# A change to a kernel

A Trainium2 kernel in Tile. Each change is traced through the code before it is run; then its result is given, and at the end why.

## The inputs

From the reference program:

~~~python
kernel_name = 'mk_prb_d1_jaxref_r2_1632b0'
~~~

The reference program's inputs, by name, type and shape:

~~~text
L0_attn_x: float32 [8, 1024, 512]
L0_attn_wq: float32 [512, 16, 32]
L0_attn_wk: float32 [512, 16, 32]
L0_attn_wv: float32 [512, 16, 32]
L0_attn_wo: float32 [512, 512]
L0_attn_omega: float32 [128, 32]
L0_attn_ln1_g: float32 [512]
L0_attn_ln1_b: float32 [512]
L0_attn_w1: float32 [512, 2048]
L0_attn_b1: float32 [2048]
L0_attn_w2: float32 [2048, 512]
L0_attn_b2: float32 [512]
L0_attn_ln2_g: float32 [512]
L0_attn_ln2_b: float32 [512]
L0_ffn_W_r: float32 [512, 512]
L0_ffn_W_k: float32 [512, 512]
L0_ffn_W_v: float32 [512, 512]
L0_ffn_mu_r: float32 [512]
L0_ffn_mu_k: float32 [512]
~~~

## The kernel

This version passes the check below. Lines that stand in the diff are not repeated here, as marked.

~~~python
import math
from contextlib import ExitStack
import concourse.bass as bass
import concourse.tile as tile
from concourse import mybir
from concourse.masks import make_identity
from concourse._compat import with_exitstack
F32 = mybir.dt.float32
F16 = mybir.dt.float16
I32 = mybir.dt.int32
AF = mybir.ActivationFunctionType
ALU = mybir.AluOpType
AX = mybir.AxisListType
PSUM = bass.MemoryType.PSUM
DRAM = bass.MemoryType.DRAM
NB, S, D = 8, 1024, 512
H, HK, M = 16, 32, 128
# ... lines 18 to 23 stand in the diff
SV = 16.0
SU = 16.0
SG = 16.0
SKA = 4.0
KSC = 32.0 ** -0.25
EPSP = 0.375
LNA = math.log(EPSP / (1e-6 * 128.0 ** 0.5))
# ... lines 31 to 36 stand in the diff
    nc = tc.nc
    const = ctx.enter_context(tc.tile_pool(name="const", bufs=1))
    dram = ctx.enter_context(tc.tile_pool(name="dram", bufs=1, space=DRAM))
    ident = const.tile([128, 128], F32)
    make_identity(nc, ident)
    ident16 = const.tile([128, 128], F16)
    nc.vector.tensor_copy(ident16, ident)
    xn_d = [dram.tile([128, D], F32, name=f"xnd{i}") for i in range(NB * 8)]
    at_d = [dram.tile([128, D], F32, name=f"atd{i}") for i in range(NB * 8)]
    ff_d = [dram.tile([128, D], F32, name=f"ffd{i}") for i in range(NB * 8)]
    def split_w(pool, dst_h, dst_l, src, scale=SW, tag="e"):
        st = pool.tile([128, 512], F32, name="wst", tag=tag, bufs=4 if tag == "e" else 3)
# ... lines 49 to 55 stand in the diff
        mv = sm([128, n, 2], "mv")
        for i, t in enumerate(ts):
            st = pool.tile([128, 6], F32, name="bst" + tag, tag="bst" + tag)
            nc.vector.bn_stats(st, t)
            nc.vector.bn_aggr(mv[:, i, :], st)
        v = sm([128, n], "va")
        nc.vector.tensor_scalar(v, mv[:, :, 1], eps, None, ALU.add)
        y = sm([128, n], "rs")
        yi = y.bitcast(I32)
# ... lines 65 to 86 stand in the diff
        nc.gpsimd.memset(ones16, 1.0)
        o3 = sp.tile([96, 128], F32, tag="e", bufs=4, name="o3")
        nc.sync.dma_start(out=o3, in_=om3)
        omf = sp.tile([96, 128], F16, tag="e", bufs=4, name="omf")
        nc.scalar.activation(omf, o3, AF.Copy, scale=SU)
        oml = sp.tile([96, 128], F16, tag="e", bufs=4, name="oml")
        nc.vector.scalar_tensor_tensor(oml, o3, SU, omf, ALU.mult, ALU.subtract)
        oms = wp.tile([99, 128], F16)
        nc.gpsimd.memset(oms[96:99, :], -SU * SU)
        nc.vector.tensor_copy(oms[0:64, :], omf[0:64, :])
        nc.vector.tensor_copy(oms[64:96, :], oml[64:96, :])
        ee = wp.tile([96, 32], F16)
        nc.vector.memset(ee[64:96, :], 0.0)
        nc.vector.tensor_copy(ee[0:32, :], ident16[0:32, 0:32])
        nc.vector.tensor_copy(ee[32:64, :], ident16[32:64, 32:64])
        mur = wp.tile([128, 4], F32)
        nc.sync.dma_start(out=mur, in_=mu_r)
        muk = wp.tile([128, 4], F32)
        nc.sync.dma_start(out=muk, in_=mu_k)
        W = {}
# ... lines 107 to 118 stand in the diff
        kst = {}
        qst = {}
        kvp = {}
        kvz = {}
        ots = {}
        def L(b, j):
# ... lines 125 to 158 stand in the diff
                for a, w in ((0, 0), (0, 1), (1, 0)):
                    nc.tensor.matmul(
                        ps, sel_s(stat[a], c), sel_m(mov[w], c), start=(n == 0), stop=(n == 11)
                    )
# ... lines 163 to 174 stand in the diff
            nc.vector.scalar_tensor_tensor(v[:, :, 33:65], p3, sc, v[:, :, 0:32], ALU.mult, ALU.subtract)
        def proj_a(kind, b, u):
            blk, g = divmod(u, NG)
# ... lines 178 to 190 stand in the diff
            ud = stk[kind, b, u]
            sk = st([99, 4, BLK], F16, "sk" + kind, 3 if kind == "q" else 2)
            for r, z in ((0, 0), (32, 1), (64, 0)):
                nc.sync.dma_start(
                    out=sk[r:r + 32, :, :], in_=ud[:, z, :].rearrange("(j k) t -> k j t", j=4)
                )
            stk[kind, b, u] = sk
        def half_sq(kind, sk):
            ub = ptr.tile([128, 4, 4, 32], F32, name="ub", tag="tr")
            for t in range(4):
                for h in range(4):
                    nc.tensor.matmul(
                        ub[:, t, h, :], sk[0:96, h, t * 128:(t + 1) * 128], ee, start=True, stop=True
                    )
            sqs = st([128, 16, 32], F32, "e", 4)
            nc.scalar.activation(sqs, ub.rearrange("p t h k -> p (t h) k"), AF.Square, scale=1.0 / SU)
            sq = st([128, 16], F32, "sq")
            nc.vector.tensor_reduce(sq, sqs, AX.X, ALU.add)
            return sq
        def proj_tok(sk, t):
            pj = ppj.tile([128, 4, 128], F32, name="pj", tag="pj")
            for h in range(4):
                nc.tensor.matmul(
                    pj[:, h, :], sk[0:96, h, t * 128:(t + 1) * 128], oms[0:96, :], start=True, stop=True
                )
            return pj
        def KB(b, u):
            sk = stk["k", b, u]
            sq = half_sq("k", sk)
            nsq = st([128, 16], F32, "nsq", 1)
# ... lines 221 to 226 stand in the diff
                bi = st([128, 4], F32, "bik", 4)
                nc.vector.scalar_tensor_tensor(
                    bi, mx, -1.0 / (SU * SU), nsq[:, t * 4:t * 4 + 4], ALU.mult, ALU.add
                )
                e = st([128, 4, 128], F32, "e", 4)
                for h in range(4):
                    nc.scalar.activation(
                        e[:, h, :], pj[:, h, :], AF.Exp, bias=bi[:, h:h + 1], scale=1.0 / (SU * SU)
                    )
                nc.vector.tensor_scalar(e, e, EPSP, None, ALU.add)
                eh = st([128, 4, 128], F16, "ekh", 4)
                if t < KH_ACT:
                    nc.scalar.copy(eh, e)
                else:
                    nc.vector.tensor_copy(eh, e)
                el = st([128, 4, 128], F16, "ekl", 4)
                nc.gpsimd.tensor_tensor(el, e, eh, ALU.subtract)
                kst[b, u].append((eh, el))
        def KC(b, u):
# ... lines 246 to 251 stand in the diff
                    hh = g * 4 + h
                    nc.tensor.matmul(
                        ac[:, h, :], eh[:, h, :], v[:, hh, :], start=(t == 0 and h == 0), stop=False,
                        skip_group_check=True,
                    )
                    nc.tensor.matmul(
                        ac[:, h, 0:33], el[:, h, :], v[:, hh, 0:33], start=False,
                        stop=(t == 3 and h == 3), skip_group_check=True,
                    )
            if blk == 0:
                kp = st([128, 4, 65], F32, f"kvp{g}", 1)
                nc.vector.tensor_copy(kp, ac)
                kvp[b, g] = kp
            else:
                kp = kvp[b, g]
                kt = st([128, 4, 65], F32, "kvt", 1)
                nc.vector.tensor_tensor(kt, kp, ac, ALU.add)
                nc.gpsimd.tensor_tensor(kt[:, :, 0:32], kt[:, :, 0:32], kt[:, :, 33:65], ALU.add)
                z = st([128, 4, 66], F16, f"kvz{g}", 1)
                nc.vector.tensor_scalar(z[:, :, 0:33], kt[:, :, 0:33], SKV, None, ALU.mult)
                kr = st([128, 4, 33], F32, "kvr", 1)
                nc.vector.scalar_tensor_tensor(
# ... lines 274 to 279 stand in the diff
                nc.scalar.activation(ep, sm[:, :, 33:66], AF.Copy, scale=EPSP / L11)
                nc.vector.scalar_tensor_tensor(ep, sm[:, :, 0:33], EPSP, ep, ALU.mult, ALU.add)
                kvz[b, g] = (z, ep)
        def QB(b, u):
            sk = stk["q", b, u]
# ... lines 285 to 290 stand in the diff
            nc.vector.tensor_scalar(c0, mx, 1.0 / (SU * SU), None, ALU.mult)
            c1 = st([128, 4, 4], F32, "c1", 1)
            nc.vector.scalar_tensor_tensor(
                c1, sq.rearrange("p (t h) -> p t h", t=4), 0.5, c0, ALU.mult, ALU.add
            )
            cc = st([128, 4, 3, 4], F16, "cc")
            nc.vector.tensor_copy(cc[:, :, 0, :], c1)
            c2 = st([128, 4, 4], F32, "c2", 1)
# ... lines 299 to 304 stand in the diff
            ct = st([12, BLK], F16, "ct", 1)
            nc.scalar.copy(ct, tp.rearrange("p t k -> p (t k)"))
            cd = dram.tile([12, BLK], F16, name="cd", tag="cd", bufs=4)
            nc.sync.dma_start(out=cd, in_=ct)
            nc.sync.dma_start(out=sk[96:99, :, :], in_=cd.rearrange("(a h) t -> a h t", h=4))
        def QC(b, u):
# ... lines 311 to 317 stand in the diff
                eh = st([128, BLK], F16, "eqh", 6)
                if h < QH_ACT:
                    nc.scalar.copy(eh, e)
                else:
                    nc.vector.tensor_copy(eh, e)
                el = st([128, BLK], F16, "eql", 6)
                nc.gpsimd.tensor_tensor(el, e, eh, ALU.subtract)
                r.append((eh, el))
            qst[b, u] = r
# ... lines 327 to 334 stand in the diff
                    eh, el = qst[b, u][h]
                    nc.tensor.matmul(
                        ac[:, h, :], eh[:, tt], z[:, h, :], start=True, stop=False, skip_group_check=True
                    )
                    nc.tensor.matmul(
                        ac[:, h, 0:33], el[:, tt], z[:, h, 0:33], start=False, stop=True,
                        skip_group_check=True,
                    )
                nm = st([128, 4, 33], F32, "nm", 2)
                nc.vector.scalar_tensor_tensor(nm, ac[:, :, 33:66], 1.0 / L11, ep, ALU.mult, ALU.add)
# ... lines 345 to 374 stand in the diff
        mixd = {}
        kact = {}
# ... lines 377 to 388 stand in the diff
                nc.gpsimd.tensor_tensor(df, xs[:, 1:HB + 1], xs[:, 0:HB], ALU.subtract)
                for nm, mu in (("k", muk), ("r", mur)):
                    xm = st([128, HB], F32, "xm", 2)
                    nc.vector.scalar_tensor_tensor(xm, df, mu[:, c:c + 1], xs[:, 0:HB], ALU.mult, ALU.add)
                    mh, ml = res[nm]
                    nc.scalar.copy(mh[:, c, :], xm)
                    nc.vector.tensor_tensor(ml[:, c, :], xm, mh[:, c, :], ALU.subtract)
            mixd[b, hb] = res
# ... lines 397 to 402 stand in the diff
                    mm3(ps[:, e, :], W["fk"], mixd[b, hb]["k"], lambda t, c: t[:, c, ds], lambda t, c: t[:, c, :])
                kr = st([128, 2, HB], F32, "kr", 1)
                nc.scalar.activation(kr, ps, AF.Relu, scale=SKA ** 0.5 / (SX * SW))
                nc.gpsimd.tensor_tensor(kr, kr, kr, ALU.mult)
                ks = slice(d2 * 2, d2 * 2 + 2)
                nc.scalar.copy(kh[:, ks, :], kr)
                nc.vector.tensor_tensor(kl[:, ks, :], kr, kh[:, ks, :], ALU.subtract)
        def ffn_r(b, j):
            hb, t = divmod(j, 2)
            ps = pmm.tile([128, 512], F32, name="psr", tag="mm")
            tt = slice(t * 128, (t + 1) * 128)
            mm3(ps, mixd[b, hb]["r"], W["fr"], lambda a, c: a[:, c, tt], lambda a, c: a[:, c, :])
            r = st([128, 512], F32, "rsg", 2)
            nc.scalar.activation(r, ps, AF.Tanh, scale=0.5 / (SX * SW))
            rr[b, j] = r
        def ffn_o(b, j):
            hb, t = divmod(j, 2)
            ps = pmm.tile([128, 512], F32, name="psf", tag="mm")
            tt = slice(t * 128, (t + 1) * 128)
            mm3(ps, kact[b, hb], W["fv"], lambda a, c: a[:, c, tt], lambda a, c: a[:, c, :])
            r = rr[b, j]
# ... lines 424 to 498 stand in the diff
                for a, w in ((0, 0), (0, 1), (1, 0)):
                    nc.tensor.matmul(
                        ps, sel_s(stat[a], c), sel_m(mov[w], c), start=(n == 0), stop=(n == 11)
# ... lines 502 to 549 stand in the diff
                nc.tensor.matmul(a, gh[:, tt], w2l[:, fc, :], start=False, stop=False)
                nc.tensor.matmul(a, gl[:, tt], w2h[:, fc, :], start=False, stop=(fc == 15))
        def fin(n):
            ys = [x1s[n][t][0] for t in range(4)]
            for t in range(4):
                nc.vector.scalar_tensor_tensor(
                    ys[t], accs[n, t], 1.0 / (SG * SW), ys[t], ALU.mult, ALU.add
                )
            for t, (mean, rs) in enumerate(ln_stats(sp, ys, 1e-6, "F")):
                i = n * 4 + t
# ... lines 560 to 568 stand in the diff
                nc.vector.tensor_tensor(y, y, xi, ALU.add)
                nc.sync.dma_start(out=out[i * 128:(i + 1) * 128, :], in_=y)
        for t in range(4):
            pre(0, t)
        for n in range(NBK):
            for fc in range(17):
                if fc < 16:
                    mlp1(n, fc)
                if fc >= 1:
                    mlp2(n, fc - 1)
                if 6 <= fc < 10 and n + 1 < NBK:
                    pre(n + 1, fc - 6)
            fin(n)
_INS = [
    "x", "wq", "wk", "wv", "wo", "om3", "ln1_g", "ln1_b", "w1", "b1", "w2", "b2",
    "ln2_g", "ln2_b", "wr", "wkk", "wvv", "mu_r", "mu_k",
]
def kernel(**inputs):
    import numpy as np
    import concourse.bacc as bacc
    from concourse.bass_utils import run_bass_kernel_spmd
    a = {k: np.asarray(v) for k, v in inputs.items()}
    A = lambda n: a["L0_attn_" + n]
    Fn = lambda n: a["L0_ffn_" + n]
    data = {
        "x": A("x").reshape(NB * S, D),
        "wq": A("wq").reshape(D, D),
        "wk": A("wk").reshape(D, D),
        "wv": A("wv").reshape(D, D),
        "wo": A("wo"),
        "om3": np.concatenate([A("omega").T] * 3, axis=0),
        "ln1_g": A("ln1_g"),
        "ln1_b": A("ln1_b"),
        "w1": A("w1"),
        "b1": A("b1").reshape(16, 128).T,
        "w2": A("w2"),
        "b2": A("b2"),
        "ln2_g": A("ln2_g"),
        "ln2_b": A("ln2_b"),
        "wr": Fn("W_r").T,
        "wkk": Fn("W_k").T,
        "wvv": Fn("W_v").T,
        "mu_r": Fn("mu_r").reshape(4, 128).T,
        "mu_k": Fn("mu_k").reshape(4, 128).T,
    }
    nc = bacc.Bacc("TRN2", target_bir_lowering=False, num_devices=1)
    arrays, args = {}, []
    for name in _INS:
        v = np.ascontiguousarray(data[name])
        arrays[f"in_{name}"] = v
        args.append(
# ... lines 620 to 626 stand in the diff
~~~

## The check

Each version is built for the chip and then run in the instruction-level simulator with its race detector on. The run must end, and the outputs must be finite and agree with the reference within bounds. A version can fail by a data race, a semaphore race, a deadlock, NaN or inf, wrong values, a read of memory that it has not written, or a refusal by the build. The simulator fills memory that was never written with NaN and refuses most reads of bytes that still belong to an earlier tile. Tile gives a tile its slot at its first write; tiles of one tag take their slots in the order in which the code first writes them, while other ready work may be reordered; a deadlock over slots is found when the kernel is built.

## Change 1, to the kernel above

~~~diff
--- before.py
+++ after.py
@@ -18,6 +18,7 @@
 FF = 2048
 NG = 4
 BLK = 512
+XO = 16
 NBK = NB * S // BLK
 SX = 4.0
 SW = 256.0
@@ -31,6 +32,23 @@
 SKV = 2.0 ** -2 / (2.0 ** 15 * SV)
 L11 = 2.0 ** 11
 KH_ACT, QH_ACT = 2, 4
+EARLY = {
+    "v", "skk", "ekh", "ekl", "kvp0", "kvp1", "kvp2", "kvp3", "kvt", "kvr", "xt", "mxk", "bik", "nsq",
+}
+LOW = {"xb", "mhk", "mlk", "mhr", "mlr", "kh", "kl", "rsg", "xs", "df", "xm", "kr", "skq"}
+FD0, FDEF = 56, 8
+LANES = {
+    "L": (0.0, 0.2),
+    "big": (0.0, 0.13),
+    "QB": (0.0, 0.1),
+    "KB": (0.06, 0.17),
+    "QC": (0.5, 0.13),
+    "KC": (0.04, 0.17),
+    "QD": (0.02, 0.17),
+    "QE": (0.5, 0.2),
+    "pl": (0.9, 0.02),
+    "mix": (0.03, 0.17),
+}
 @with_exitstack
 def block_kernel(ctx, tc, x, wq, wk, wv, wo, om3, ln1_g, ln1_b, w1, b1, w2, b2,
                  ln2_g, ln2_b, wr, wkk, wvv, mu_r, mu_k, out):
@@ -49,7 +67,7 @@
         nc.sync.dma_start(out=st, in_=src)
         nc.scalar.activation(dst_h, st, AF.Copy, scale=scale)
         nc.vector.scalar_tensor_tensor(dst_l, st, scale, dst_h, ALU.mult, ALU.subtract)
-    def ln_stats(pool, ts, eps, tag):
+    def ln_stats(pool, ts, eps, tag, scale=1.0):
         n = len(ts)
         def sm(shape, nm, dt=F32):
             return pool.tile(shape, dt, name=nm + tag, tag=nm + tag)
@@ -65,22 +83,50 @@
         nc.vector.tensor_scalar(yi, v.bitcast(I32), 1, None, ALU.logical_shift_right)
         nc.vector.tensor_scalar(yi, yi, -1, 0x5F3759DF, ALU.mult, ALU.add)
         w = sm([128, n], "nw")
-        for _ in range(3):
+        for f in (1.0, 1.0, scale):
             nc.vector.tensor_tensor(w, v, y, ALU.mult)
             nc.vector.tensor_tensor(w, w, y, ALU.mult)
-            nc.vector.tensor_scalar(w, w, -0.5, 1.5, ALU.mult, ALU.add)
+            nc.vector.tensor_scalar(w, w, -0.5 * f, 1.5 * f, ALU.mult, ALU.add)
             nc.vector.tensor_tensor(y, y, w, ALU.mult)
         return [(mv[:, i, 0:1], y[:, i:i + 1]) for i in range(n)]
+    bctx = ctx.enter_context(ExitStack())
+    def load_mlp(pool, w1h, w1l, w2h, w2l):
+        def stage():
+            return pool.tile([128, 512], F32, name="wst", tag="wst", bufs=3)
+        for q in range(4):
+            for c in range(4):
+                stg = stage()
+                nc.sync.dma_start(out=stg, in_=w1[c * 128:(c + 1) * 128, q * 512:(q + 1) * 512])
+                s4 = stg.rearrange("p (f k) -> p f k", f=4)
+                qs = slice(q * 4, q * 4 + 4)
+                nc.scalar.activation(w1h[:, qs, c, :], s4, AF.Copy, scale=SW)
+                nc.vector.scalar_tensor_tensor(
+                    w1l[:, qs, c, :], s4, SW, w1h[:, qs, c, :], ALU.mult, ALU.subtract
+                )
+                yield
+            for fc in range(q * 4, q * 4 + 4):
+                stg = stage()
+                nc.sync.dma_start(out=stg, in_=w2[fc * 128:(fc + 1) * 128, :])
+                nc.scalar.activation(w2h[:, fc, :], stg, AF.Copy, scale=SW)
+                nc.vector.scalar_tensor_tensor(
+                    w2l[:, fc, :], stg, SW, w2h[:, fc, :], ALU.mult, ALU.subtract
+                )
+                yield
     with ExitStack() as actx:
+        early = ExitStack()
+        wL = actx.enter_context(tc.tile_pool(name="wL", bufs=1))
+        spL = actx.enter_context(tc.tile_pool(name="spL", bufs=2))
         wp = actx.enter_context(tc.tile_pool(name="wA", bufs=1))
         sp = actx.enter_context(tc.tile_pool(name="spA", bufs=2))
+        wE = early.enter_context(tc.tile_pool(name="wE", bufs=1, side="right"))
+        spE = early.enter_context(tc.tile_pool(name="spE", bufs=2, side="right"))
+        ptr = actx.enter_context(tc.tile_pool(name="ptr", bufs=2, space=PSUM))
+        ppj = actx.enter_context(tc.tile_pool(name="ppj", bufs=3, space=PSUM))
+        pac = actx.enter_context(tc.tile_pool(name="pac", bufs=1, space=PSUM))
         pmm = actx.enter_context(tc.tile_pool(name="pmm", bufs=2, space=PSUM))
-        ptr = actx.enter_context(tc.tile_pool(name="ptr", bufs=2, space=PSUM))
-        ppj = actx.enter_context(tc.tile_pool(name="ppj", bufs=2, space=PSUM))
-        pac = actx.enter_context(tc.tile_pool(name="pac", bufs=1, space=PSUM))
-        ppt = actx.enter_context(tc.tile_pool(name="ppt", bufs=1, space=PSUM))
         def st(shape, dt, name, bufs=2):
-            return sp.tile(shape, dt, name=name, tag=name, bufs=bufs)
+            pool = spE if name in EARLY else spL if name in LOW else sp
+            return pool.tile(shape, dt, name=name, tag=name, bufs=bufs)
         b15 = wp.tile([128, 1], F32)
         nc.gpsimd.memset(b15, LNA)
         ones16 = wp.tile([128, 128], F16)
@@ -107,12 +153,14 @@
         for nm, src in (
             ("v", wv), ("k", wk), ("q", wq), ("fk", wkk), ("fr", wr), ("fv", wvv), ("o", wo)
         ):
-            wh = wp.tile([128, 4, 512], F16, name="wh" + nm)
-            wl = wp.tile([128, 4, 512], F16, name="wl" + nm)
+            pool = wE if nm in "vkq" else wp if nm == "o" else wL
+            wh = pool.tile([128, 4, 512], F16, name="wh" + nm)
+            wl = pool.tile([128, 4, 512], F16, name="wl" + nm)
             for c in range(4):
                 split_w(sp, wh[:, c, :], wl[:, c, :], src[c * 128:(c + 1) * 128, :])
             W[nm] = (wh, wl)
         xblk = {}
+        xbt = {}
         xst = {}
         vt = {}
         stk = {}
@@ -125,34 +173,34 @@
             blk = j // 4
             i = b * 8 + j
             if j % 4 == 0:
-                xp = (
-                    st([128, 4, BLK + 1], F16, "xh", 2),
-                    st([128, 4, BLK + 1], F16, "xl", 2),
-                )
-                for z in range(2):
-                    if blk == 0:
-                        nc.gpsimd.memset(xp[z][:, :, 0:1], 0.0)
-                    else:
-                        nc.gpsimd.tensor_copy(xp[z][:, :, 0:1], xblk[b, blk - 1][z][:, :, BLK:BLK + 1])
-                xblk[b, blk] = xp
+                xb = st([128, 2, 4, XO + BLK], F16, "xb", 2)
+                if blk == 0:
+                    nc.gpsimd.memset(xb[:, :, :, XO - 1:XO], 0.0)
+                else:
+                    nc.gpsimd.tensor_copy(
+                        xb[:, :, :, XO - 1:XO], xbt[b, blk - 1][:, :, :, XO + BLK - 1:XO + BLK]
+                    )
+                xbt[b, blk] = xb
+                xblk[b, blk] = (xb[:, 0], xb[:, 1])
+            xb = xbt[b, blk]
             if j % 2 == 0:
                 ts = []
                 for k in range(2):
-                    xt = st([128, D], F32, "xt", 3)
+                    xt = st([128, D], F32, "xt", 4)
                     nc.sync.dma_start(out=xt, in_=x[(i + k) * 128:(i + k + 1) * 128, :])
                     ts.append(xt)
-                xst[b, j // 2] = list(zip(ts, ln_stats(sp, ts, 1e-5, "L")))
-            xh, xl = xblk[b, blk]
-            tt = slice((j % 4) * 128 + 1, (j % 4) * 128 + 129)
+                xst[b, j // 2] = list(zip(ts, ln_stats(spE, ts, 1e-5, "L", SX)))
+            tt = slice((j % 4) * 128 + XO, (j % 4) * 128 + XO + 128)
             xt, (mean, rs) = xst[b, j // 2][j % 2]
-            xn = st([128, D], F32, "xn")
+            xn = xt
             nc.vector.tensor_scalar(xn, xt, mean, rs, ALU.subtract, ALU.mult)
             nc.sync.dma_start(out=xn_d[i], in_=xn)
-            tp = ptr.tile([128, 4, 128], F32, name="tpx", tag="tr")
-            for c in range(4):
-                nc.tensor.transpose(tp[:, c, :], xn[:, c * 128:(c + 1) * 128], ident)
-            nc.scalar.activation(xh[:, :, tt], tp, AF.Copy, scale=SX)
-            nc.vector.scalar_tensor_tensor(xl[:, :, tt], tp, SX, xh[:, :, tt], ALU.mult, ALU.subtract)
+            hl = st([128, 2, D], F16, "u2", 3)
+            nc.scalar.copy(hl[:, 0, :], xn)
+            nc.gpsimd.tensor_tensor(hl[:, 1, :], xn, hl[:, 0, :], ALU.subtract)
+            nc.sync.dma_start(
+                out=xb[:, :, :, tt], in_=hl.rearrange("p z (c k) -> p (z c) k", c=4), transpose=True
+            )
         def mm3(ps, stat, mov, sel_s, sel_m):
             n = 0
             for c in range(4):
@@ -163,12 +211,12 @@
                     n += 1
         def V(b, j):
             xp = xblk[b, j // 4]
-            tt = slice((j % 4) * 128 + 1, (j % 4) * 128 + 129)
+            tt = slice((j % 4) * 128 + XO, (j % 4) * 128 + XO + 128)
             ps = pmm.tile([128, 512], F32, name="psv", tag="mm")
             mm3(ps, xp, W["v"], lambda t, c: t[:, c, tt], lambda t, c: t[:, c, :])
             v = st([128, H, 65], F16, "v", 8)
             vt[b, j] = v
-            nc.gpsimd.memset(v[:, :, 32:33], SV)
+            nc.gpsimd.memset(v[:, :, 32:33], 1.0)
             p3 = ps.rearrange("p (h k) -> p h k", h=H)
             sc = SV / (SX * SW)
             nc.scalar.activation(v[:, :, 0:32], p3, AF.Copy, scale=sc)
@@ -178,13 +226,13 @@
             ps = pmm.tile([128, 512], F32, name="psu", tag="mm")
             gs = slice(g * 128, (g + 1) * 128)
             mm3(
-                ps, W[kind], xblk[b, blk], lambda t, c: t[:, c, gs], lambda t, c: t[:, c, 1:BLK + 1]
+                ps, W[kind], xblk[b, blk], lambda t, c: t[:, c, gs], lambda t, c: t[:, c, XO:XO + BLK]
             )
             sc = KSC * SU / (SX * SW)
             u2 = st([128, 2, BLK], F16, "u2", 3)
             nc.scalar.activation(u2[:, 0, :], ps, AF.Copy, scale=sc)
             nc.vector.scalar_tensor_tensor(u2[:, 1, :], ps, sc, u2[:, 0, :], ALU.mult, ALU.subtract)
-            ud = dram.tile([128, 2, BLK], F16, name="ud", tag="ud" + kind, bufs=6)
+            ud = dram.tile([128, 2, BLK], F16, name="ud", tag="ud" + kind, bufs=8)
             nc.sync.dma_start(out=ud, in_=u2)
             stk[kind, b, u] = ud
         def proj_l(kind, b, u):
@@ -221,6 +269,7 @@
             nc.vector.tensor_scalar(nsq, sq, -0.5, LNA, ALU.mult, ALU.add)
             kst[b, u] = []
             for t in range(4):
+                yield
                 pj = proj_tok(sk, t)
                 mx = st([128, 4], F32, "mxk", 4)
                 nc.vector.tensor_reduce(mx, pj, AX.X, ALU.max)
@@ -246,6 +295,8 @@
             blk, g = divmod(u, NG)
             ac = pac.tile([128, 4, 65], F32, name="ackv", tag="ac")
             for t in range(4):
+                if t:
+                    yield
                 eh, el = kst[b, u][t]
                 v = vt[b, blk * 4 + t]
                 for h in range(4):
@@ -274,6 +325,11 @@
                     kr, kt[:, :, 0:33], SKV, z[:, :, 0:33], ALU.mult, ALU.subtract
                 )
                 nc.vector.tensor_scalar(z[:, :, 33:66], kr, L11, None, ALU.mult)
+                kvz[b, g] = z
+        def KD(b, u):
+            blk, g = divmod(u, NG)
+            if blk == 1:
+                z = kvz[b, g]
                 sm = pac.tile([128, 4, 66], F32, name="acs", tag="ac")
                 nc.tensor.matmul(sm, ones16, z, start=True, stop=True)
                 ep = st([128, 4, 33], F32, f"eps{g}", 1)
@@ -285,6 +341,7 @@
             sq = half_sq("q", sk)
             mx = st([128, 4, 4], F32, "mxq")
             for t in range(4):
+                yield
                 pj = proj_tok(sk, t)
                 nc.vector.tensor_reduce(mx[:, t, :], pj, AX.X, ALU.max)
             c0 = st([128, 4, 4], F32, "c0", 1)
@@ -299,6 +356,7 @@
             nc.vector.tensor_tensor(c2, c1, cc[:, :, 0, :], ALU.subtract)
             nc.vector.tensor_copy(cc[:, :, 1, :], c2)
             nc.vector.tensor_tensor(cc[:, :, 2, :], c2, cc[:, :, 1, :], ALU.subtract)
+            yield
             tp = ptr.tile([12, 4, 128], F16, name="tpc", tag="tr")
             for t in range(4):
                 nc.tensor.transpose(tp[:, t, :], cc[:, t, :, :].rearrange("p a h -> p (a h)"), ident16)
@@ -311,7 +369,9 @@
             sk = stk["q", b, u]
             r = []
             for h in range(4):
-                pt = ppt.tile([128, BLK], F32, name="pt", tag="pt")
+                if h:
+                    yield
+                pt = ppj.tile([128, BLK], F32, name="pt", tag="pj")
                 nc.tensor.matmul(pt, oms, sk[:, h, :], start=True, stop=True)
                 e = st([128, BLK], F32, "e", 4)
                 nc.scalar.activation(e, pt, AF.Exp, bias=b15, scale=1.0 / (SU * SU))
@@ -327,8 +387,10 @@
         def QD(b, u):
             blk, g = divmod(u, NG)
             z, ep = kvz[b, g]
-            ots[b, u] = []
-            for t in range(4):
+            ot = ots[b, u] = st([128, 4, 128], F32, "ot", 2)
+            for t in range(4):
+                if t:
+                    yield
                 tt = slice(t * 128, (t + 1) * 128)
                 ac = pac.tile([128, 4, 66], F32, name="acn", tag="ac")
                 for h in range(4):
@@ -345,30 +407,27 @@
                 nc.vector.tensor_tensor(nm, ac[:, :, 0:33], nm, ALU.add)
                 rc = st([128, 4], F32, "rc", 3)
                 nc.vector.reciprocal(rc, nm[:, :, 32:33].rearrange("p h o -> p (h o)"))
-                ot = st([128, 128], F32, "ot", 5)
                 nc.gpsimd.tensor_tensor(
-                    ot.rearrange("p (h k) -> p h k", h=4),
+                    ot[:, t, :].rearrange("p (h k) -> p h k", h=4),
                     nm[:, :, 0:32],
                     rc[:, :, None].to_broadcast([128, 4, 32]),
                     ALU.mult,
                 )
-                ots[b, u].append(ot)
         def QE(b, u):
-            tp = ptr.tile([128, 4, 128], F32, name="tpo", tag="tr")
-            for t in range(4):
-                nc.tensor.transpose(tp[:, t, :], ots[b, u][t], ident)
-            oh = st([128, 4, 128], F16, "oh", 6)
-            nc.scalar.activation(oh, tp, AF.Copy, scale=SV)
-            ol = st([128, 4, 128], F16, "ol", 6)
-            nc.vector.scalar_tensor_tensor(ol, tp, SV, oh, ALU.mult, ALU.subtract)
-            ots[b, u] = (oh, ol)
+            ot = ots[b, u]
+            o2 = st([128, 2, 4, 128], F16, "u2", 3)
+            nc.scalar.copy(o2[:, 0], ot)
+            nc.gpsimd.tensor_tensor(o2[:, 1], ot, o2[:, 0], ALU.subtract)
+            oT = st([128, 2, 4, 128], F16, "oT", 7)
+            nc.sync.dma_start(out=oT, in_=o2.rearrange("p z t k -> p (z t) k"), transpose=True)
+            ots[b, u] = (oT[:, 0], oT[:, 1])
         def O(b, j):
             i = b * 8 + j
             blk, t = divmod(j, 4)
             ps = pmm.tile([128, 512], F32, name="pso", tag="mm")
             o4 = [[ots[b, blk * 4 + c][z] for c in range(4)] for z in range(2)]
             mm3(ps, o4, W["o"], lambda a, c: a[c][:, t, :], lambda t, c: t[:, c, :])
-            so = st([128, D], F32, "so", 2)
+            so = st([128, D], F32, "so", 1)
             nc.scalar.activation(so, ps, AF.Copy, scale=1.0 / (SV * SW))
             nc.sync.dma_start(out=at_d[i], in_=so)
         HB = 256
@@ -377,12 +436,14 @@
         rr = {}
         def mix(b, hb):
             blk, o = divmod(hb, 2)
-            o *= HB
+            o = o * HB + XO - 1
             hh, ll = xblk[b, blk]
             res = {}
             for nm in ("k", "r"):
                 res[nm] = (st([128, 4, HB], F16, "mh" + nm, 1), st([128, 4, HB], F16, "ml" + nm, 1))
             for c in range(4):
+                if c:
+                    yield
                 xs = st([128, HB + 1], F32, "xs", 1)
                 nc.gpsimd.tensor_tensor(xs, hh[:, c, o:o + HB + 1], ll[:, c, o:o + HB + 1], ALU.add)
                 df = st([128, HB], F32, "df", 1)
@@ -397,6 +458,8 @@
         def ffn_k(b, hb):
             kh, kl = kact[b, hb] = (st([128, 4, HB], F16, "kh", 1), st([128, 4, HB], F16, "kl", 1))
             for d2 in range(2):
+                if d2:
+                    yield
                 ps = pmm.tile([128, 2, HB], F32, name="psk", tag="mm")
                 for e in range(2):
                     ds = slice((d2 * 2 + e) * 128, (d2 * 2 + e + 1) * 128)
@@ -424,75 +487,83 @@
             nc.vector.scalar_tensor_tensor(r, r, 1.0, ps, ALU.add, ALU.mult)
             nc.sync.dma_start(out=ff_d[b * 8 + j], in_=r)
         NU = NB * 8
-        for n in range(NU + 17):
-            def run(f, lag, *pre):
+        def chain(*fs):
+            for f in fs:
+                r = f()
+                if r is not None:
+                    yield from r
+                yield
+        def slot(n):
+            def at(f, lag, *pre):
                 if 0 <= n - lag < NU:
                     b, u = divmod(n - lag, 8)
-                    f(*pre, b, u)
-            run(L, 0)
-            run(QB, 8)
-            run(KB, 5)
-            run(V, 3)
-            run(proj_a, 4, "k")
-            run(proj_l, 4, "k")
-            run(proj_a, 4, "q")
-            run(proj_l, 7, "q")
-            run(QC, 9)
-            run(KC, 6)
-            run(QD, 10)
-            run(QE, 11)
+                    return [lambda: f(*pre, b, u)]
+                return []
+            def fat(f, lag):
+                k = n - lag
+                if k >= FD0:
+                    k = max(k - FDEF, FD0) if k >= FD0 + FDEF else NU
+                return [lambda: f(*divmod(k, 8))] if 0 <= k < NU else []
+            big = at(V, 2) + at(proj_a, 4, "k") + at(proj_a, 4, "q")
             if n % 2 == 0:
-                run(lambda b, u: mix(b, u // 2), 4)
-                run(lambda b, u: ffn_k(b, u // 2), 4)
-                run(ffn_r, 4)
+                big += fat(lambda b, u: ffn_k(b, u // 2), 4) + fat(ffn_r, 4) + fat(ffn_r, 3)
             else:
-                run(ffn_r, 4)
-                run(lambda b, u: ffn_o(b, u - 1), 4)
-                run(ffn_o, 4)
-            if (n - 14) % 4 == 0:
-                run(O, 14)
-                run(O, 13)
-            if (n - 15) % 4 == 0:
-                run(O, 13)
-                run(O, 12)
-    with ExitStack() as bctx:
-        wp = bctx.enter_context(tc.tile_pool(name="wB", bufs=1))
-        sp = bctx.enter_context(tc.tile_pool(name="spB", bufs=2))
-        pw1 = bctx.enter_context(tc.tile_pool(name="pw1", bufs=2, space=PSUM))
-        pgm = bctx.enter_context(tc.tile_pool(name="pgm", bufs=2, space=PSUM))
-        pacc = bctx.enter_context(tc.tile_pool(name="pacc", bufs=4, space=PSUM))
+                big += fat(lambda b, u: ffn_o(b, u - 1), 4) + fat(ffn_o, 4)
+                k = (n - 17) % 4
+                big += at(O, 17 + k // 2) + at(O, 16 + k // 2)
+            lanes = [
+                (*LANES["L"], at(L, 0)),
+                (*LANES["big"], big),
+                (*LANES["QB"], at(QB, 10)),
+                (*LANES["KB"], at(KB, 5)),
+                (*LANES["QC"], at(QC, 11)),
+                (*LANES["KC"], at(KC, 6)),
+                (*LANES["QD"], at(KD, 7) + at(QD, 12)),
+                (*LANES["QE"], at(QE, 13)),
+                (*LANES["pl"], at(proj_l, 4, "k") + at(proj_l, 9, "q")),
+            ]
+            if n % 2 == 1:
+                lanes.append((*LANES["mix"], fat(lambda b, u: mix(b, u // 2), 3)))
+            return [[off, k, st, chain(*fs)] for k, (off, st, fs) in enumerate(lanes) if fs]
+        for n in range(NU + 21):
+            if n == NU + 7:
+                early.close()
+                wB = bctx.enter_context(tc.tile_pool(name="wB", bufs=1, side="right"))
+                w1h = wB.tile([128, 16, 4, 128], F16, name="w1h")
+                w1l = wB.tile([128, 16, 4, 128], F16, name="w1l")
+                w2h = wB.tile([128, 16, 512], F16, name="w2h")
+                w2l = wB.tile([128, 16, 512], F16, name="w2l")
+                loads = load_mlp(wB, w1h, w1l, w2h, w2l)
+            if n >= NU + 7:
+                for _ in range(3):
+                    next(loads, None)
+            todo = slot(n)
+            while todo:
+                todo.sort(key=lambda q: q[:2])
+                q = todo[0]
+                try:
+                    next(q[3])
+                    q[0] += q[2]
+                except StopIteration:
+                    todo.pop(0)
+        for _ in loads:
+            pass
+    with ExitStack() as bctx2:
+        sp = bctx2.enter_context(tc.tile_pool(name="spB", bufs=2, reuse_waits="tile"))
+        pw1 = bctx2.enter_context(tc.tile_pool(name="pw1", bufs=2, space=PSUM, reuse_waits="tile"))
         def st(shape, dt, name, bufs=2):
             return sp.tile(shape, dt, name=name, tag=name, bufs=bufs)
         def bvec(src, name):
-            t = wp.tile([128, D], F32, name=name)
+            t = sp.tile([128, D], F32, name=name, tag=name, bufs=1)
             nc.sync.dma_start(out=t, in_=src[None, :].to_broadcast([128, D]))
             return t
-        b1t = wp.tile([128, 16], F32)
+        b1t = sp.tile([128, 16], F32, name="b1t", tag="b1t", bufs=1)
         nc.sync.dma_start(out=b1t, in_=b1)
         g1 = bvec(ln1_g, "g1")
         be1 = bvec(ln1_b, "be1")
         bb2 = bvec(b2, "bb2")
         g2 = bvec(ln2_g, "g2")
         be2 = bvec(ln2_b, "be2")
-        w1h = wp.tile([128, 16, 4, 128], F16, name="w1h")
-        w1l = wp.tile([128, 16, 4, 128], F16, name="w1l")
-        w2h = wp.tile([128, 16, 512], F16, name="w2h")
-        w2l = wp.tile([128, 16, 512], F16, name="w2l")
-        for q in range(4):
-            for c in range(4):
-                f = lambda t: t[:, q * 4:(q + 1) * 4, c, :]
-                stg = sp.tile([128, 4, 128], F32, name="wst", tag="g", bufs=3)
-                nc.sync.dma_start(
-                    out=stg,
-                    in_=w1[c * 128:(c + 1) * 128, q * 512:(q + 1) * 512].rearrange(
-                        "p (f k) -> p f k", f=4
-                    ),
-                )
-                nc.scalar.activation(f(w1h), stg, AF.Copy, scale=SW)
-                nc.vector.scalar_tensor_tensor(f(w1l), stg, SW, f(w1h), ALU.mult, ALU.subtract)
-            for k in range(4):
-                fc = q * 4 + k
-                split_w(sp, w2h[:, fc, :], w2l[:, fc, :], w2[fc * 128:(fc + 1) * 128, :], tag="g")
         def mm3(ps, stat, mov, sel_s, sel_m):
             n = 0
             for c in range(4):
@@ -502,48 +573,50 @@
                     )
                     n += 1
         x1T = {}
+        x1b = {}
         x1s = {}
         def pre(n, t):
             if t == 0:
-                x1T[n] = (st([128, 4, BLK], F16, "x1h"), st([128, 4, BLK], F16, "x1l"))
+                x1b[n] = st([128, 2, 4, BLK], F16, "x1b")
+                x1T[n] = (x1b[n][:, 0], x1b[n][:, 1])
                 ts = []
                 for k in range(4):
                     s = st([128, 512], F32, "x1", 8)
                     nc.sync.dma_start(out=s, in_=at_d[n * 4 + k])
                     xn = st([128, 512], F32, "xnr", 3)
                     nc.sync.dma_start(out=xn, in_=xn_d[n * 4 + k])
-                    nc.gpsimd.tensor_tensor(s, s, xn, ALU.add)
+                    nc.vector.scalar_tensor_tensor(s, xn, 1.0 / SX, s, ALU.mult, ALU.add)
                     ts.append(s)
                 x1s[n] = list(zip(ts, ln_stats(sp, ts, 1e-6, "P")))
-            xh, xl = x1T[n]
             tt = slice(t * 128, (t + 1) * 128)
             x1, (mean, rs) = x1s[n][t]
             nc.vector.tensor_scalar(x1, x1, mean, rs, ALU.subtract, ALU.mult)
             nc.gpsimd.tensor_tensor(x1, x1, g1, ALU.mult)
             nc.gpsimd.tensor_tensor(x1, x1, be1, ALU.add)
-            tp = pgm.tile([128, 4, 128], F32, name="tpp", tag="gm")
-            for c in range(4):
-                nc.tensor.transpose(tp[:, c, :], x1[:, c * 128:(c + 1) * 128], ident)
-            nc.scalar.activation(xh[:, :, tt], tp, AF.Copy, scale=SX)
-            nc.vector.scalar_tensor_tensor(xl[:, :, tt], tp, SX, xh[:, :, tt], ALU.mult, ALU.subtract)
+            hl = st([128, 2, D], F16, "hl", 2)
+            nc.scalar.activation(hl[:, 0, :], x1, AF.Copy, scale=SX)
+            nc.vector.scalar_tensor_tensor(hl[:, 1, :], x1, SX, hl[:, 0, :], ALU.mult, ALU.subtract)
+            nc.sync.dma_start(
+                out=x1b[n][:, :, :, tt], in_=hl.rearrange("p z (c k) -> p (z c) k", c=4), transpose=True
+            )
             nc.gpsimd.tensor_tensor(x1, x1, bb2, ALU.add)
         gel = {}
         accs = {}
         def mlp1(n, fc):
-            ps = pw1.tile([128, BLK], F32, name="psw1", tag="w1")
+            ps = pw1.tile([128, BLK], F32, name="psw1", tag="w1", bufs=4)
             mm3(ps, (w1h, w1l), x1T[n], lambda a, c: a[:, fc, c, :], lambda a, c: a[:, c, :])
             g = st([128, BLK], F32, "g", 3)
             nc.scalar.activation(g, ps, AF.Gelu, scale=1.0 / (SX * SW), bias=b1t[:, fc:fc + 1])
-            gh = st([128, BLK], F16, "gh", 3)
+            gh = st([128, BLK], F16, "gh", 2)
             nc.vector.tensor_scalar(gh, g, SG, None, ALU.mult)
-            gl = st([128, BLK], F16, "gl", 3)
+            gl = st([128, BLK], F16, "gl", 2)
             nc.vector.scalar_tensor_tensor(gl, g, SG, gh, ALU.mult, ALU.subtract)
             gel[n, fc] = (gh, gl)
         def mlp2(n, fc):
             gh, gl = gel[n, fc]
             for t in range(4):
                 if fc == 0:
-                    accs[n, t] = pacc.tile([128, 512], F32, name="acc", tag="acc")
+                    accs[n, t] = pw1.tile([128, 512], F32, name="acc", tag="acc", bufs=4)
                 a = accs[n, t]
                 tt = slice(t * 128, (t + 1) * 128)
                 nc.tensor.matmul(a, gh[:, tt], w2h[:, fc, :], start=(fc == 0), stop=False)
@@ -560,9 +633,9 @@
                 y = ys[t]
                 nc.vector.tensor_scalar(y, y, mean, rs, ALU.subtract, ALU.mult)
                 nc.gpsimd.tensor_tensor(y, y, g2, ALU.mult)
-                f = st([128, 512], F32, "f", 3)
+                f = st([128, 512], F32, "f", 2)
                 nc.sync.dma_start(out=f, in_=ff_d[i])
-                xi = st([128, 512], F32, "xi", 3)
+                xi = st([128, 512], F32, "xi", 2)
                 nc.sync.dma_start(out=xi, in_=x[i * 128:(i + 1) * 128, :])
                 nc.gpsimd.tensor_tensor(xi, xi, be2, ALU.add)
                 nc.vector.scalar_tensor_tensor(xi, f, 0.5 / (SKA * SW), xi, ALU.mult, ALU.add)
@@ -620,7 +693,7 @@
             nc.dram_tensor(f"in_{name}", v.shape, mybir.dt.from_np(v.dtype), kind="ExternalInput").ap()
         )
     args.append(nc.dram_tensor("out_0", (NB * S, D), F32, kind="ExternalOutput").ap())
-    with tile.TileContext(nc) as tc:
+    with tile.TileContext(nc, schedule_with_timeline_sim=True) as tc:
         block_kernel(tc, *args)
     r = run_bass_kernel_spmd(nc, [arrays], core_ids=[0])
     return r.results[0]["out_0"].reshape(NB, S, D)
~~~

### Trace

1. Hunks in order.
 - Constants: `XO = 16`, tag sets `EARLY`/`LOW`, `FD0, FDEF`, `LANES`.
 - `ln_stats` gains `scale`. `load_mlp` becomes a generator into pool `wB`.
 - Pools split into `wL`, `spL`, `wA`, `spA` and right-side `wE`, `spE`. PSUM becomes ptr 2, ppj 3, pac 1, pmm 2.
 - Weights move by kind. `L` uses one `xb` tile, an in-place `xn`, and a DMA transpose from tag `u2`.
 - `V` writes 1.0 in column 32. `ud` gets 8 bufs. KB, KC, QB, QC, QD, mix and ffn_k yield; KD is split from KC.
 - QC's `pt` joins tag `pj`. QD fills one `ot`; QE transposes by DMA into `oT`.
 - The main loop is replaced by `slot`, `chain`, `at`, `fat`, with new lags and a new schedule of `O`.
 - Second phase: `spB`, `pw1` (4+4 bufs), a DMA transpose into `x1b`, fewer buffers.
 - `TileContext` gets `schedule_with_timeline_sim=True`.

2. LayerNorm scale. The last Newton trip uses f = 4, so w = 4(1.5 − 0.5·v·y²) and y becomes 4y. `xn` is then SX times the normalized value, and `hl` needs no further scale. `xn_d` is 4 times larger too; `pre` reads it with `xn, 1.0 / SX, s`. The scales agree.

3. Is the ones column at 1.0 consistent? Values in columns 0:32 keep SV = 16, so numerator over denominator is now 16 times the attention output. QE formerly applied `scale=SV` and now copies. `O` still divides by `SV * SW`. It closes.

4. Is the DMA transpose legal? The Trainium skill's DMA page asks for a 2-byte dtype, partitions in multiples of 16, an SBUF destination aligned to 32 bytes, and an HWDGE issuer. Data is F16 on 128 partitions, issued from `nc.sync`. `tt` starts at 16 + 128k elements, or 32 + 256k bytes; a row is 528·2 = 1056 = 33·32 bytes. `oT` and `x1b` rows are 256 and 1024 bytes. All transposes come from SP, so there is one stream. The carry column is `XO - 1` = 15, and mix reads from `o * HB + XO - 1`: 15 or 271, length 257, ending at 272 or 528. In bounds.

5. PSUM: 2+3+1+2 = 8 banks; `pt` is 2 KiB like `pj`. In phase two, 4+4 = 8. Both fit.

6. SBUF in bytes per partition.
 - Right: wE 6·4096 = 24576; spE: v 16640, skk 8192, ekh+ekl 8192, kvp 4224, kvt+kvr 1600, xt 8192, small 640, giving 47680. Right totals 72256.
 - Left: wL 24576; spL: xb 16896, mixes 8192, kh/kl 4096, rsg 4096, xs 1056, df 1024, xm 2048, kr 2048, skq 12288, giving 51744. wA is about 8864. spA: e 8192, u2 6144, eqh/eql 12288, oT 14336, ot 4096, so 2048, ct 1024, z and eps 4352, nm 1088, small 736, giving 54304. const is 768.
 - Total 212512 against about 208 KiB. It fits on the printed tiles, narrowly. `wB` needs 65536 + 6144 = 71680, below 72256.

7. Does `early.close()` at n = 71 come too soon? Last uses: V at n = 65, proj_a at 67, KB at 68, KC at 69. KD at 70 reads `kvz`, which is in spA. It closes.

8. `xb` has 2 bufs. Block B is first written at n = 4B. Block B−2's last proj_a is at n = 4B−1, its last mix at 4B−3. In batch 7 `fat` defers 8 trips: k = 56..63 give nothing, k = 64..71 give 56..63; blocks 14 and 15 stay live with no later block. It closes.

9. FFN buffers with one slot. Half-block hb: mix at n = 2hb+3, ffn_k and both ffn_r (lags 4, 3) at 2hb+4, both ffn_o at 2hb+5. The next mix at 2hb+5 rewrites mh after all its readers. `kh` is rewritten at 2hb+6. `rsg` holds two. It closes. For `proj_l` k, lane pl at 0.9 follows proj_a's 0.13 within a trip, so `stk` exists.

10. `O` schedule: is every j run? The old loop ran, at n = 14+4m, lags 14 and 13 (units 4m, 4m+1), and at n = 15+4m, lags 13 and 12 (units 4m+2, 4m+3). The new lines, on odd n only:
 `k = (n - 17) % 4`
 `big += at(O, 17 + k // 2) + at(O, 16 + k // 2)`
 - n = 17: k = 0, lags 17 and 16, units 0 and 1.
 - n = 19: k = 2, k // 2 = 1, lags 18 and 17, units 1 and 2.
 - n = 21: k = 0, units 4 and 5. n = 23: units 5 and 6.
 - Middle, n = 49: units 32, 33; n = 51: units 33, 34.
 - Last: the range ends at n = 84. n = 77: units 60, 61. n = 79: units 61, 62. n = 81: lag 17 gives 64, outside `< NU`, and lag 16 gives 65, nothing.
 Units 4m+1 run twice; units 4m+3 never run.

11. Does another line supply unit 3? `at` calls `f(*pre, b, u)` for exactly unit n − lag, and `O(b, j)` writes only `at_d[b * 8 + j]` through `nc.sync.dma_start(out=at_d[i], in_=so)`. No other printed line issues `O` or writes `at_d`; `at_d` entries are separate `dram` tiles. So `at_d[3], at_d[7], …, at_d[63]`, sixteen tiles, have no writer. The duplicate of 4m+1 rewrites the same values.

12. Who reads them? `pre(0, 0)` runs k = 0..3 with `nc.sync.dma_start(out=s, in_=at_d[n * 4 + k])`; at k = 3 it loads `at_d[3]`. That is the first block of phase two, reached on every schedule. Memory never written is NaN-filled.

13. Remaining places. `oT` has 7 bufs: at n = 19+4m QE writes unit 4m+6 while 4m..4m+6 are live, exactly seven. `ud` q spans lags 4 to 9, six live of 8. Phase two's `hl`, `x1b` and `bb2` are written before their reads.

14. Weighing. Scales, alignment, banks, space and slot lifetimes close on the printed lines. The certain fault is the missing `O` for every fourth token tile: `pre` must read `at_d[3]`, which nothing has written. The forecast is a failure on a read of never-written memory.

Verdict before the run: it reads memory that it has not written, or goes out of bounds (chance of passing: 4 in 100).

### Result

The version produced NaN or inf.

~~~text
NonfiniteError: atd3_134 has 65536 nan elements, 100%
~~~

## Trying a fix

Steps 10 to 12 of the trace found it: `atd3_134` is `at_d[3]`, all 65536 of its 128 x 512 elements unwritten, because `17 + k // 2` at n = 19 runs units 1 and 2. The repair must run units 2 and 3 there, so lags 17 and 16 must hold on every odd trip.

~~~diff
--- before.py
+++ after.py
@@ -510,6 +510,5 @@
             else:
                 big += fat(lambda b, u: ffn_o(b, u - 1), 4) + fat(ffn_o, 4)
-                k = (n - 17) % 4
-                big += at(O, 17 + k // 2) + at(O, 16 + k // 2)
+                big += at(O, 17) + at(O, 16)
             lanes = [
                 (*LANES["L"], at(L, 0)),
~~~

Odd trips 17 to 79 now run units n - 17 and n - 16, so all 64 tiles are written once. `QE` makes unit 3 at n = 16, before `O` starts at 17. At n = 19 seven `oT` tiles are live; unit 7 reuses the first slot at n = 20, after unit 3 has read it. No space is added. The remaining risk is wrong values or a race in the second phase, which the NaN could have hidden. Chance of passing: 88 in 100.

The patched version passed the check.

The pass confirms that every `at_d` tile the second phase loads is now written; the patched version was not run on a chip. The patch cures the fault and gives up no part of the change or its overlap. The forecast's unit and `oT` counts hold. One word is too strong: "must run units 2 and 3 there", since a trip such as n = 18, after `QE` makes unit 3 at n = 16, could also issue `O` for them.

## Why change 1 failed

The deciding rule is the check's own: memory never written is NaN, so each `at_d` tile that `pre` loads needs an `O` for exactly its unit. The old loop kept this by pairing lags 14 and 13 at n = 14 + 4m with 13 and 12 one trip later. With the second pair two trips later, the lags have to stay unchanged.

A chip, not run, would be harmed by the code alone: sixteen 128-row blocks would take whatever DRAM held in place of their attention output.

The trace in hindsight. The forecast named the right fault and tile, but step 14 and the verdict expected a failure on a read of never-written memory, where the run reported NaN. Step 10 decided it by running the lags by hand; steps 11 and 12 followed the missing unit 3 to the tile that the message names.

The first run got past the build, which settles the doubt over step 6's narrow 212512 bytes of about 208 KiB; that sum counted printed tiles only. The patched version passes the simulator with the same scales, transposes, pools and seven `oT` slots, so the questions of steps 3, 4 and 13 are settled there too. The trace named no second fault, and the patched version showed none.

To carry over. When a change rewrites the lags that schedule a producer, list the units it issues over one whole period and at the end of the range, and check that each one the consumer loads occurs. Here, shifting the lag by `k // 2` cancelled half of the advance in `n`.
